# A change to a kernel

A Trainium2 kernel in raw Bass. Each change is traced through the code before it is run; then its result is given, and at the end why.

## The inputs

From the reference program:

~~~python
kernel_name = 'mk_vit_tower_postln_d1_tok_img256_r4_55465c'
~~~

The reference program's inputs, by name, type and shape:

~~~text
x: float32 [4, 1, 1024, 64]
L0_tok_d_gamma_batched: float32 [1024, 1024]
L0_tok_Wq: float32 [64, 64]
L0_tok_bq: float32 [64]
L0_tok_Wk: float32 [64, 64]
L0_tok_bk: float32 [64]
L0_tok_Wv: float32 [64, 64]
L0_tok_bv: float32 [64]
L0_tok_Wo: float32 [64, 64]
L0_tok_bo: float32 [64]
L0_tok_prelu_a: float32 []
L0_attn_W_in: float32 [64, 256]
L0_attn_b_in: float32 [256]
L0_attn_W_conv: float32 [128, 128]
L0_attn_b_conv: float32 [128]
L0_attn_A_log: float32 [128, 16]
L0_attn_W_bc: float32 [128, 32]
L0_attn_b_bc: float32 [32]
L0_attn_W_dt: float32 [128, 128]
L0_attn_b_dt: float32 [128]
L0_attn_W_out: float32 [128, 64]
L0_attn_b_out: float32 [64]
L0_ffn_route_id: int32 [64]
L0_ffn_Wi: float32 [128, 64]
L0_ffn_bi: float32 [128]
L0_ffn_Wr: float32 [2, 16, 128, 128]
L0_ffn_br: float32 [2, 16, 128]
L0_ffn_Ws: float32 [2, 1, 128, 128]
L0_ffn_bs: float32 [2, 1, 128]
L0_ffn_Wo: float32 [64, 128]
L0_ffn_bo: float32 [64]
~~~

## The kernel

This version passes the check below. Parts that the changes do not touch are left out, as marked.

~~~python
from contextlib import ExitStack
import concourse.bass as bass
from concourse import mybir
F32 = mybir.dt.float32
BF16 = mybir.dt.bfloat16
I32 = mybir.dt.int32
ALU = mybir.AluOpType
ACT = mybir.ActivationFunctionType
AX = mybir.AxisListType
P = 128
IMAGES = 4
T = 1024
D = 64
INNER = 128
STATES = 16
HID = 128
EXPERTS = 16
LAYERS = 2
HALF = T // 2
TILES = T // P
GROUPS = 64
GROUPS_IMG = GROUPS // IMAGES
GROUP = T // GROUPS_IMG
STEPS = STATES
EPS = 1e-5
USE_Q, USE_S, USE_CONV, USE_GATE, USE_BC, USE_DT = 0, 2, 18, 20, 22, 24
WORK_USES = 26
SCORES = []
# ... lines 29 to 63 stand in the diff
for _name, _cols in PACK:
    PACK_AT[_name] = (PACK_COLS, _cols)
    PACK_COLS += _cols
PACK_FIRST = PACK_AT["ident"][0]
def vit_layer(nc, xT, gammaT, packed, routed_w, route, out):
    with ExitStack() as ctx:
        def sb(name, shape, dt=F32):
            return ctx.enter_context(nc.sbuf_tensor(name, shape, dt))
        def ps(name, shape):
            return ctx.enter_context(nc.psum_tensor(name, shape, F32))
        def sem(name):
            return ctx.enter_context(nc.semaphore(name))
        pack = sb("pack", [P, PACK_COLS])
        gam = sb("gam", [P, TILES, T])
        expert_w = sb("expert_w", [P, LAYERS, EXPERTS + 1, HID])
        group_w = sb("group_w", [P, GROUPS_IMG, LAYERS, HID])
        wvo = sb("wvo", [P, D])
        wqk = sb("wqk", [P, P])
# ... lines 82 to 100 stand in the diff
        gate = sb("gate", [P, 2, T])
        delta = sb("delta", [P, 2, T])
        u = sb("u", [P, 2, T])
        ub = sb("ub", [P, 3, T])
        h = sb("h", [P, 3, T])
        c_row = sb("c_row", [P, 4, T])
# ... lines 107 to 120 stand in the diff
        acc_r = ps("acc_r", [P, HALF])
        tail = ps("tail", [P, HALF])
        bc_dram = nc.dram_tensor("bc_dram", (IMAGES, 2 * STATES, T), F32, kind="Internal").ap()
        def const(name, rows=P, row0=0):
            at, cols = PACK_AT[name]
            return pack[row0:row0 + rows, at:at + cols]
        ident = const("ident")
# ... lines 128 to 130 left out
        s_gam = [sem(f"gamma_loaded_{j}") for j in range(TILES)]
        s_x = sem("x_loaded")
        s_route = sem("route_loaded")
        s_rw = sem("expert_weights_loaded")
        s_ones = sem("ones_row_set")
        s_wvo = sem("folded_weights_ready")
# ... lines 137 to 142 stand in the diff
        s_cw = sem("combined_weights_ready")
        s_gw = [sem(f"group_weights_loaded_{g}") for g in range(2)]
        work_full = sem("work_full")
        work_read = sem("work_read")
        tail_full = sem("tail_full")
        tail_read = sem("tail_read")
        side_full = sem("side_full")
        side_read = sem("side_read")
        v_full = sem("v_full")
        v_ready = sem("v_ready")
        gv_done = sem("mixed_used")
        prelu_part = sem("prelu_parts")
# ... lines 155 to 161 stand in the diff
        decay_ready = sem("decay_ready")
        ub_ready = sem("ub_ready")
        scan_done = sem("scan_done")
        c_loaded = [sem(f"c_row_loaded_{i}") for i in range(4)]
# ... lines 166 to 180 stand in the diff
            return [(b, m) for b, m in ((p - 2, n + STEPS), (p - 1, n)) if 0 <= b < IMAGES and m < LAST_STEPS]
        def step_of(p, n):
            head = p + 1 if p + 1 < IMAGES else None
            scan = p if 0 <= p < IMAGES else None
            return head, scan, last_steps(p, n), STEPS * p + n
        def work_use(image, use):
            return WORK_USES * image + use
        def tail_use(image, use):
            return TAIL_SETUP + TAIL_USES * image + use
# ... lines 190 to 199 stand in the diff
        def tail_taken(image, use):
            _, _, read, before = tail_at(image, use)
# ... lines 202 to 213 stand in the diff
            sp.dma_start(x_in[0:D, :], xT[0]).then_inc(s_x, 16)
            sp.dma_start(gam[:, 0, :], gammaT[0:P, :]).then_inc(s_gam[0], 16)
            for j in range(1, TILES):
                sp.dma_start(gam[:, j, :], gammaT[j * P:(j + 1) * P, :]).then_inc(s_gam[j], 16)
            sp.dma_start(expert_w[:, :, 0:EXPERTS, :], routed_w).then_inc(s_rw, 16)
            def load_c(k):
                b, n = k // STEPS, k % STEPS
                if k >= 4:
                    sp.wait_ge(hc_ready, k - 3)
                sp.dma_start(c_row[:, k % 4, :], bc_dram[b, STATES + n, :].partition_broadcast(P))\
                    .then_inc(c_loaded[k % 4], 16)
            def load_b(k):
                b, n = k // STEPS, k % STEPS
                if n == 0:
                    sp.wait_ge(bc_stored, 16 * (b + 1))
                if k >= 3:
                    sp.wait_ge(ub_ready, k - 2)
                sp.dma_start(b_row[:, k % 3, :], bc_dram[b, n, :].partition_broadcast(P)).then_inc(b_loaded[k % 3], 16)
# ... lines 232 to 238 left out
            for p in PHASES:
                for n in range(STEPS):
                    head, scan, last, k = step_of(p, n)
                    if head is not None and n == 11 and head + 1 < IMAGES:
                        sp.wait_ge(work_full, work_use(head, USE_CONV))
                        sp.dma_start(x_in[0:D, :], xT[head + 1]).then_inc(s_x, 16)
                    if head is not None and n == 14:
                        sp.wait_ge(work_read, work_use(head, USE_BC) + 2)
                        sp.dma_start(bc_dram[head], mixed[0:2 * STATES, 0, :]).then_inc(bc_stored, 16)
# ... lines 248 to 251 left out
                    for b, m in last:
                        if m < 8:
                            if b == 0 and m == 0:
                                sp.wait_ge(s_rt, 5)
# ... lines 256 to 263 stand in the diff
                                    .then_inc(stored, 16)
            sp.wait_ge(stored, 32 * IMAGES)
        @block.tensor
        def _(pe):
            def warm_up(bank, operand, times):
                for _ in range(times):
                    nc.tensor.matmul(bank[:, 0:2 * INNER], operand[:, 0:P], operand, start=True, stop=True)
# ... lines 271 to 276 left out
            nc.tensor.matmul(tail[:, 320:321], const("w_conv"), const("b_main"), start=True, stop=True)\
                .then_inc(tail_full, 1)
            def begin_work(image, use):
                if work_use(image, use) >= 2:
                    pe.wait_ge(work_read, work_use(image, use) - 1)
            def begin_tail(image, use):
                _, _, read, before = tail_at(image, use)
# ... lines 284 to 295 left out
            def states_out(k):
# ... lines 297 to 300 left out
                for c in range(TILES):
                    mm = nc.tensor.matmul(acc_y[:, c * P:(c + 1) * P], hc[:, k % 2, c * P:(c + 1) * P], ident,
                                          start=(n == 0 and c % 4 == 0), stop=(n == STATES - 1), is_transpose=True,
                                          skip_group_check=True)
                mm.then_inc(hc_used, 1)
# ... lines 306 to 309 left out
                    pe.wait_ge(s_wvo, 1)
                project(b, USE_Q, wqk[:, :], x_in)
            def values(b):
# ... lines 313 to 319 stand in the diff
                mm.then_inc(v_full, 1)
            def head_part(b, n):
                for unit in SCORES[n - 1] if n else ():
# ... lines 323 to 325 left out
                    pe.wait_ge(work_read, work_use(b, USE_S + unit) + 1)
                    if j == 0:
                        pe.wait_ge(v_ready, b + 1)
                    for i in range(2):
                        mm = nc.tensor.matmul(acc_r[D * i:D * i + D, :], v_sb[:, j, :],
                                              mixed[:, j % 2, i * HALF:(i + 1) * HALF],
                                              start=(j == 0), stop=(j == TILES - 1), skip_group_check=True)
                    mm.then_inc(gv_done, 1)
# ... lines 334 to 350 left out
            def conv_product(b):
                warm_up(work, gam[:, 0, 0:2 * INNER], 3)
                pe.wait_ge(h_ready, b + 1)
# ... lines 354 to 356 left out
            def head_late(b, n):
# ... lines 358 to 361 left out
                if n == 11:
                    pe.wait_ge(work_read, work_use(b, USE_CONV) + 2)
                    project(b, USE_BC, const("w_bc"), xc)
            def head_early(b, n):
                if n == 12:
                    project(b, USE_DT, const("w_dt"), xc)
            def last_part(b, n, half_step):
# ... lines 369 to 378 stand in the diff
                    i = use - USE_YT
                    pe.wait_ge(y_read, b + 1)
# ... lines 381 to 398 stand in the diff
                    layer, i = (use - USE_L1) // 2, (use - USE_L1) % 2
                    if layer == 0:
                        pe.wait_ge(s_gw[i], 16 * 8 * (b + 1))
                    for g in range(8 * i, 8 * i + 8):
# ... lines 403 to 414 stand in the diff
            for p in PHASES:
                for n in range(STEPS):
                    head, scan, last, k = step_of(p, n)
                    for b, m in last:
# ... lines 419 to 423 left out
                    if head is not None:
                        head_part(head, n)
                    for b, m in last:
                        last_part(b, m, LATE)
# ... lines 428 to 444 stand in the diff
            act.dma_start(pack[:, 0:PACK_FIRST], packed[:, 0:PACK_FIRST]).then_inc(s_pack, 16)
            act.dma_start(pack[:, PACK_FIRST:], packed[:, PACK_FIRST:]).then_inc(s_pack2, 16)
            act.preload_act_table_set("natural_log_exp_and_others")
# ... lines 448 to 457 stand in the diff
                    act.wait_ge(scan_done, k)
                nc.scalar.activation(decay[:, :], delta[:, b % 2, :], ACT.Exp, scale=neg_a[:, n:n + 1])\
                    .then_inc(decay_ready, 1)
            def halves(b, use, dst, func, **kw):
                for i in range(2):
                    act.wait_ge(work_full, work_use(b, use + i) + 1)
                    nc.scalar.activation(dst[:, i * HALF:(i + 1) * HALF], work[:, i * HALF:(i + 1) * HALF], func, **kw)\
                        .then_inc(work_read, 1)
            def gates(b):
                if b >= 2:
                    act.wait_ge(*tail_taken(b - 2, USE_YT + 1))
                halves(b, USE_GATE, gate[:, b % 2, :], ACT.Silu, bias=const("b_gate"))
                act.preload_act_table_set("natural_log_exp_and_others")
            def queries(b):
                halves(b, USE_Q, qT, ACT.Copy)
            def head_part(b, n):
                if n == 0:
# ... lines 475 to 520 stand in the diff
                    nc.scalar.activation(f[:, i * HALF:(i + 1) * HALF], bank[:, :], ACT.Relu, bias=const("b_i"))\
                        .then_inc(tail_taken(b, use)[0], 1)
                if use in (USE_L2, USE_L2 + 1):
                    layer, i = 1, use - USE_L2
                    act.wait_ge(*tail_filled(b, use))
                    for g in range(8 * i, 8 * i + 8):
                        op = nc.scalar.activation(f[:, g * GROUP:(g + 1) * GROUP],
                                                  bank[:, (g % 8) * GROUP:(g % 8 + 1) * GROUP], ACT.Relu,
                                                  bias=group_b[:, layer, GROUPS_IMG * b + g:GROUPS_IMG * b + g + 1])
                    op.then_inc(tail_taken(b, use)[0], 1)
            queries(0)
# ... lines 532 to 542 stand in the diff
                        last_part(b, m, EARLY)
                    if head is not None:
                        head_part(head, n)
# ... lines 546 to 552 left out
        def _(pool):
            def combine_weights():
                pool.wait_ge(s_pack2, 16)
                for layer in range(LAYERS):
                    at = PACK_AT["w_s"][0] + layer * HID
# ... lines 558 to 561 left out
                for layer in range(LAYERS):
                    w = expert_w[:, layer, 0:EXPERTS, :]
                    nc.gpsimd.tensor_tensor(w, w, expert_w[:, layer, EXPERTS, :].unsqueeze(1)
                                            .broadcast_to([P, EXPERTS, HID]), ALU.add).then_inc(s_cw, 1)
                pool.wait_ge(s_cw, 2)
                pool.sem_inc(s_cw, 1)
            def drive(k):
                b, n = k // STEPS, k % STEPS
                if n == 0:
                    pool.wait_ge(u_ready, b + 1)
# ... lines 572 to 576 left out
            def weigh(k):
                pool.wait_ge(scan_done, k + 1)
                pool.wait_ge(c_loaded[k % 4], 16 * (k // 4 + 1))
                if k >= 2:
# ... lines 581 to 602 stand in the diff
                        combine_weights()
        @block.vector
        def _(dve):
            nc.vector.memset(w_mc[:, :, :], 0.0).then_inc(s_mc0, 1)
            nc.vector.memset(x_in[D:P, :], 0.0).then_inc(s_ones, 1)
            dve.wait_ge(s_ones, 1)
            nc.vector.memset(x_in[D:D + 1, :], 1.0).then_inc(s_ones, 1)
            dve.wait_ge(tail_full, 1)
            dve.wait_ge(s_pack, 16)
            nc.vector.tensor_copy(wqk[:, :], tail[:, D:D + P]).then_inc(s_wvo, 1)
            nc.vector.tensor_copy(wvo[:, :], tail[:, 0:D]).then_inc(s_wvo, 1)
# ... lines 614 to 617 left out
            nc.vector.tensor_tensor(b_mc[:, :], tail[:, 320:321], const("b_conv"), ALU.add).then_inc(s_wvo, 1)
# ... lines 619 to 622 left out
            def routes():
# ... lines 624 to 627 left out
                nc.vector.tensor_scalar(onehot[:, :], route_f[:, :], const("expert", EXPERTS), None, ALU.is_equal)\
# ... lines 629 to 631 left out
                nc.vector.scalar_tensor_tensor(out=route_ok[:, 1, :], in0=route_f[0:1, :], scalar=float(EXPERTS - 1),
                                               in1=route_ok[:, 0, :], op0=ALU.is_le, op1=ALU.mult).then_inc(s_rt, 1)
# ... lines 634 to 638 left out
                nc.vector.tensor_scalar(route_x[:, :], route_ok[:, 0, :], float(EXPERTS), None, ALU.add)\
                    .then_inc(s_rt, 1)
            def group_bias():
# ... lines 642 to 650 stand in the diff
                if k >= 3:
                    dve.wait_ge(hc_ready, k - 2)
                nc.vector.tensor_tensor_scan(h[:, k % 3, :], decay[:, :], ub[:, k % 3, :], 0.0,
                                             ALU.mult, ALU.add).then_inc(scan_done, 1)
            def head_part(b, n):
                for unit in SCORES[n]:
                    j, i = unit // 2, unit % 2
                    at = slice(i * HALF, (i + 1) * HALF)
                    if b == 0:
                        dve.wait_ge(s_gam[j], 16)
                    dve.wait_ge(work_full, work_use(b, USE_S + unit) + 1)
                    if b and unit == 0:
                        dve.wait_ge(bc_stored, 16 * b)
                    if b and unit == 2:
                        dve.wait_ge(u_ready, b)
                    if TILES * b + j >= 2 and i == 0:
                        dve.wait_ge(gv_done, TILES * b + j - 1)
# ... lines 668 to 724 stand in the diff
                if use in (USE_YT, USE_YT + 1):
                    at = slice((use - USE_YT) * HALF, (use - USE_YT + 1) * HALF)
                    dve.wait_ge(*tail_filled(b, use))
# ... lines 728 to 741 stand in the diff
                    for g in range(8 * i, 8 * i + 8):
                        at = GROUPS_IMG * b + g
                        op = nc.vector.tensor_scalar(f[:, g * GROUP:(g + 1) * GROUP],
# ... lines 745 to 778 stand in the diff
                        head_part(head, n)
                    if scan is not None:
                        scan_step(k)
                    if head is None:
                        for b, m in last:
                            last_part(b, m, EARLY)
                    for b, m in last:
# ... lines 786 to 793 stand in the diff
                        routes()
                    if p == -1 and n == 13:
                        group_bias()
def kernel(**inputs):
# ... lines 798 to 802 left out
    att = {n[len("L0_attn_"):]: v for n, v in a.items() if n.startswith("L0_attn_")}
    ffn = {n[len("L0_ffn_"):]: v for n, v in a.items() if n.startswith("L0_ffn_")}
    packed = np.zeros((P, PACK_COLS), np.float32)
    def place(name, value, row0=0, col0=0):
        at = PACK_AT[name][0] + col0
        packed[row0:row0 + value.shape[0], at:at + value.shape[1]] = value
# ... lines 809 to 822 left out
    for i in range(4):
        place("w_bc", att["W_bc"], 0, 2 * STATES * i)
        place("b_bc", att["b_bc"][:, None], 2 * STATES * i)
# ... lines 826 to 838 stand in the diff
        place("w_s", ffn["Ws"][layer, 0].T, 0, HID * layer)
    place("expert", np.arange(EXPERTS, dtype=np.float32)[:, None])
# ... lines 841 to 854 left out
~~~

## The check

Each version is built for the chip and then run in the instruction-level simulator with its race detector on. The run must end, and the outputs must be finite and agree with the reference within bounds. A version can fail by a data race, a semaphore race, a deadlock, NaN or inf, wrong values, a read of memory that it has not written, or a refusal by the build. The simulator fills memory that was never written with NaN and refuses most reads of bytes that still belong to an earlier tile. The race detector takes semaphore waits and drains, with what follows from them, as order. Queue order serves between TensorE's matmuls and transposes, except in the row-tile case below; on another engine it does not order a compute instruction's write after an earlier compute instruction's read, whatever the distance. It also counts as data races, when nothing orders them, two engines on one PSUM bank and 32-partition quadrant, reads included; two matmuls from different row tiles of one tiling mode into one bank and quadrant; and two Pool instructions in which different Q7 cores both read or both write the same 16 partitions, the cores being counted from each operand's start partition. A wait on an engine's compute instruction covers its earlier compute instructions. Most reads of SBUF or PSUM bytes last written under another tensor's name are refused, padding included.

## Change 1, to the kernel above

~~~diff
--- before.py
+++ after.py
@@ -29,35 +29,32 @@
 for _count in (0, 2, 2, 2, 2, 2, 2, 2, 2, 0, 0, 0, 0, 0, 0, 0):
     _first = sum(len(x) for x in SCORES)
     SCORES.append(range(_first, _first + _count))
-USE_YT, USE_OUT1, USE_X1, USE_H1, USE_F0, USE_L1, USE_L2, USE_OUT2 = 0, 2, 3, 4, 5, 7, 9, 11
-TAIL_USES = 12
+USE_YT, USE_OUT1, USE_VAR1, USE_F0, USE_L1, USE_L2, USE_OUT2, USE_VAR2, USE_ROWS = 0, 2, 3, 4, 6, 8, 10, 11, 12
+TAIL_USES = 13
 TAIL_SETUP = 2
 EARLY, LATE = 0, 1
 TAIL_AT = {
-    (2, LATE): USE_YT, (3, LATE): USE_YT + 1, (4, LATE): USE_OUT1, (5, LATE): USE_X1, (9, LATE): USE_H1,
-    (11, LATE): USE_F0, (12, LATE): USE_F0 + 1, (13, LATE): USE_L1, (14, LATE): USE_L1 + 1,
-    (15, LATE): USE_L2, (16, LATE): USE_L2 + 1, (17, LATE): USE_OUT2,
+    (2, LATE): USE_YT, (3, LATE): USE_YT + 1, (4, LATE): USE_OUT1, (5, LATE): USE_VAR1,
+    (7, LATE): USE_F0, (8, LATE): USE_F0 + 1, (9, LATE): USE_L1, (10, LATE): USE_L1 + 1,
+    (11, LATE): USE_L2, (12, LATE): USE_L2 + 1, (13, LATE): USE_OUT2, (14, LATE): USE_VAR2, (16, LATE): USE_ROWS,
 }
 TAIL_FROM = {
-    USE_OUT1: (USE_YT, USE_YT + 1), USE_X1: (USE_OUT1,), USE_F0: (USE_H1,), USE_F0 + 1: (USE_H1,),
-    USE_L1: (USE_F0,), USE_L1 + 1: (USE_F0 + 1,), USE_L2: (USE_L1,), USE_L2 + 1: (USE_L1 + 1,),
-    USE_OUT2: (USE_L2,),
+    USE_OUT1: (USE_YT, USE_YT + 1), USE_L1: (USE_F0,), USE_L1 + 1: (USE_F0 + 1,), USE_L2: (USE_L1,),
+    USE_L2 + 1: (USE_L1 + 1,), USE_OUT2: (USE_L2, USE_L2 + 1),
 }
-LN_AT = (6, 18)
 ALONE = IMAGES - 2
 TAIL_AT_ALONE = {
-    (2, LATE): USE_YT, (3, LATE): USE_YT + 1, (4, LATE): USE_OUT1, (5, LATE): USE_X1, (9, LATE): USE_H1,
-    (10, LATE): USE_F0, (11, EARLY): USE_F0 + 1, (11, LATE): USE_L1, (12, LATE): USE_L1 + 1,
-    (13, LATE): USE_L2, (14, LATE): USE_L2 + 1, (15, LATE): USE_OUT2,
+    (2, LATE): USE_YT, (3, EARLY): USE_YT + 1, (4, LATE): USE_OUT1, (5, LATE): USE_VAR1,
+    (7, EARLY): USE_F0, (7, LATE): USE_F0 + 1, (8, LATE): USE_L1, (9, LATE): USE_L1 + 1,
+    (10, LATE): USE_L2, (11, LATE): USE_L2 + 1, (12, LATE): USE_OUT2, (13, LATE): USE_VAR2, (15, LATE): USE_ROWS,
 }
-LN_AT_ALONE = (6, 16)
-LAST_STEPS = LN_AT[1] + 4
+LAST_STEPS = 19
 PACK = [
     ("wqb", P), ("wkb", P), ("wvb", P), ("wo_tok", D), ("w_main_t", 2 * D), ("w_conv", INNER), ("b_main", 1),
-    ("b_conv", 1), ("bo_tok", 1), ("prelu_a", 1), ("a_log", STATES),
+    ("b_conv", 1), ("bo_tok", 1), ("prelu_a", 1), ("eps", 1), ("a_log", STATES),
     ("ident", P), ("w_gate", 2 * INNER), ("b_gate", 1), ("w_bc", 4 * 2 * STATES), ("b_bc", 1),
-    ("w_dt", INNER), ("b_dt", 1), ("w_out", D), ("b_out", 1), ("w_i", HID), ("b_i", 1),
-    ("w_o", D), ("b_o", D), ("b_r", LAYERS * HID), ("b_s", LAYERS), ("w_s", LAYERS * HID), ("expert", 1),
+    ("w_dt", INNER), ("b_dt", 1), ("w_out_t", INNER), ("b_out", 1), ("w_i", HID), ("b_i", 1),
+    ("w_o_t", HID), ("b_o", 1), ("centre", P), ("average", P), ("b_r", LAYERS * HID), ("b_s", LAYERS), ("w_s", LAYERS * HID), ("expert", 1),
 ]
 PACK_AT = {}
 PACK_COLS = 0
@@ -82,19 +79,20 @@
         w_mc = sb("w_mc", [P, 2, INNER])
         b_mc = sb("b_mc", [P, 1])
         neg_a = sb("neg_a", [P, STATES])
+        neg_ba = sb("neg_ba", [P, 2])
         route_i = sb("route_i", [EXPERTS, GROUPS], I32)
         route_f = sb("route_f", [EXPERTS, GROUPS])
         onehot = sb("onehot", [EXPERTS, GROUPS])
         route_ok = sb("route_ok", [1, 2, GROUPS])
         route_x = sb("route_x", [1, GROUPS], I32)
         group_b = sb("group_b", [P, LAYERS, GROUPS])
-        ln_s = sb("ln_s", [P, 5, TILES])
+        w_out_c = sb("w_out_c", [P, D])
+        w_o_c = sb("w_o_c", [P, D])
+        b_c = sb("b_c", [P, 2])
         x_in = sb("x_in", [P, T])
         qT = sb("qT", [P, T])
-        sp_pos = sb("sp_pos", [P, T])
         v_sb = sb("v_sb", [P, TILES, D])
         mixed = sb("mixed", [P, 2, T])
-        pre = sb("pre", [P, 2, HALF])
         hT = sb("hT", [P, 2, HALF])
         bc = mixed[:, 0, :]
         xc = mixed[:, 1, :]
@@ -107,14 +105,13 @@
         b_row = sb("b_row", [P, 3, T])
         hc = sb("hc", [P, 2, T])
         y_t = sb("y_t", [P, T])
-        h1T = y_t[:, 0:HALF]
         ln_x = sb("ln_x", [P, HALF])
         ln_q = sb("ln_q", [P, HALF])
-        h1 = sb("h1", [P, HALF])
-        h1b = sb("h1b", [P, HALF])
+        h1T = sb("h1T", [P, HALF])
+        ln_y = sb("ln_y", [P, HALF])
+        res = sb("res", [P, HALF])
         f = sb("f", [P, T])
         yg = f
-        res = ln_q
         acc_y = ps("acc_y", [P, T])
         decay = ps("decay", [P, T])
         work = ps("work", [P, T])
@@ -137,6 +134,7 @@
         s_mc0 = sem("conv_weights_zeroed")
         s_ea = sem("exp_a_ready")
         s_na = sem("neg_a_ready")
+        s_neg = sem("negative_bias_and_slope_ready")
         s_rt = sem("route_steps")
         s_ri = sem("route_or_none_ready")
         s_ws = sem("shared_weights_ready")
@@ -155,7 +153,6 @@
         h_ready = sem("h_ready")
         bc_stored = sem("bc_stored")
         sp_step = sem("softplus_steps")
-        sp_pos_ready = sem("softplus_positive_ready")
         delta_ready = sem("delta_ready")
         u_ready = sem("u_ready")
         b_loaded = [sem(f"b_row_loaded_{i}") for i in range(3)]
@@ -166,15 +163,10 @@
         hc_ready = sem("hc_ready")
         hc_used = sem("hc_used")
         y_read = sem("y_read")
-        ln_sum = sem("ln_sum")
-        ln_cent = sem("ln_centred")
         ln_sq = sem("ln_squared")
-        ln_var = sem("ln_variance")
-        ln_std = sem("ln_variance_eps")
         ln_log = sem("ln_log_steps")
-        ln_pow = sem("ln_scale_ready")
         ln_out = sem("ln_out")
-        h1b_ready = sem("h1_with_bias")
+        rows_ready = sem("rows_ready")
         stored = sem("out_stored")
         PHASES = range(-1, IMAGES + 2)
         def last_steps(p, n):
@@ -190,10 +182,9 @@
         def tail_at(image, use):
             if image < ALONE:
                 return tail[:, :], tail_full, tail_read, tail_use(image, use)
-            before = TAIL_USES // 2 * (image - ALONE) + use // 2
             if use % 2 == 0:
-                return tail[:, :], tail_full, tail_read, tail_use(ALONE, 0) + before
-            return work[:, 0:HALF], side_full, side_read, before
+                return tail[:, :], tail_full, tail_read, tail_use(ALONE, 0) + 7 * (image - ALONE) + use // 2
+            return work[:, 0:HALF], side_full, side_read, 6 * (image - ALONE) + use // 2
         def tail_filled(image, use):
             _, full, _, before = tail_at(image, use)
             return full, before + 1
@@ -202,12 +193,11 @@
             return read, before + 1
         def tail_to_fill(image, n, half_step):
             return (TAIL_AT if image < ALONE else TAIL_AT_ALONE).get((n, half_step))
-        def ln_at(image):
-            return LN_AT if image < ALONE else LN_AT_ALONE
         def tail_to_read(image, n, half_step):
             return tail_to_fill(image, n, EARLY) if half_step == LATE else tail_to_fill(image, n - 1, LATE)
-        def bcast(ap, shape):
-            return ap.unsqueeze(2).broadcast_to(shape)
+        def norm_to_apply(image, n, half_step):
+            use = tail_to_read(image, n, EARLY) if half_step == LATE else tail_to_read(image, n - 1, LATE)
+            return use if use in (USE_VAR1, USE_VAR2) else None
         block = ctx.enter_context(nc.Block())
         @block.sync
         def _(sp):
@@ -256,8 +246,8 @@
                                 sp.wait_ge(s_cw, 3)
                             load_group(b, 2 * m)
                             load_group(b, 2 * m + 1)
-                        if m == ln_at(b)[1] + 3:
-                            sp.wait_ge(ln_out, 2 * b + 2)
+                        if m == LAST_STEPS - 1:
+                            sp.wait_ge(rows_ready, b + 1)
                             for i in range(2):
                                 sp.dma_start(out[b, i * HALF:(i + 1) * HALF, :].rearrange("(c t) d -> t c d", t=P),
                                              res[:, :].rearrange("p (c i d) -> p i c d", d=D, i=2)[:, i, :, :])\
@@ -313,7 +303,7 @@
                 if b == 0:
                     pe.wait_ge(s_wvo, 2)
                 else:
-                    pe.wait_ge(prelu_part, 2 * b)
+                    pe.wait_ge(h_ready, b)
                 for c in range(TILES):
                     mm = nc.tensor.matmul(acc_r[:, c * D:(c + 1) * D], x_in[:, c * P:(c + 1) * P],
                                           wvo[:, :], start=True, stop=True)
@@ -369,10 +359,6 @@
                 use = tail_to_fill(b, n, half_step)
                 if use is None:
                     return
-                if b == IMAGES - 1 and use == USE_H1:
-                    warm_up(decay, gam[:, 0, 0:2 * INNER], 7)
-                if b == IMAGES - 1 and use == USE_OUT2:
-                    warm_up(decay, gam[:, 0, 0:2 * INNER], 2)
                 begin_tail(b, use)
                 bank = tail_at(b, use)[0]
                 if use in (USE_YT, USE_YT + 1):
@@ -381,18 +367,17 @@
                     for c in range(4 * i, 4 * i + 4):
                         mm = nc.tensor.transpose(bank[:, (c % 4) * P:(c % 4 + 1) * P], y_t[:, c * P:(c + 1) * P], ident)
                 elif use == USE_OUT1:
+                    nc.tensor.matmul(bank[:, :], const("centre"), hT[:, b % 2, :], start=True, stop=False,
+                                     skip_group_check=True)
                     for i in range(2):
-                        mm = nc.tensor.matmul(bank[D * i:D * i + D, :], const("w_out"), yg[:, i * HALF:(i + 1) * HALF],
-                                              start=True, stop=True, skip_group_check=True)
-                elif use == USE_X1:
-                    for c in range(TILES // 2):
-                        mm = nc.tensor.transpose(bank[:, c * P:(c + 1) * P], yg[:, c * P:(c + 1) * P], ident)
-                elif use == USE_H1:
-                    pe.wait_ge(ln_out, 2 * b + 1)
-                    for c in range(TILES // 2):
-                        mm = nc.tensor.transpose(bank[:, c * P:(c + 1) * P], h1[:, c * P:(c + 1) * P], ident)
+                        mm = nc.tensor.matmul(bank[D * i:D * i + D, :], w_out_c[:, :], yg[:, i * HALF:(i + 1) * HALF],
+                                              start=False, stop=True, skip_group_check=True)
+                elif use in (USE_VAR1, USE_VAR2):
+                    pe.wait_ge(ln_sq, 2 * b + (1 if use == USE_VAR1 else 2))
+                    mm = nc.tensor.matmul(bank[:, :], const("average"), ln_q[:, :], start=True, stop=True)
                 elif use in (USE_F0, USE_F0 + 1):
                     i = use - USE_F0
+                    pe.wait_ge(ln_out, 2 * b + 1)
                     mm = nc.tensor.matmul(bank[:, :], const("w_i", D, D * i), h1T[D * i:D * i + D, :],
                                           start=True, stop=True)
                 elif use in (USE_L1, USE_L1 + 1, USE_L2, USE_L2 + 1):
@@ -403,12 +388,15 @@
                         mm = nc.tensor.matmul(bank[:, (g % 8) * GROUP:(g % 8 + 1) * GROUP], group_w[:, g, layer, :],
                                               f[:, g * GROUP:(g + 1) * GROUP], start=True, stop=True)
                 elif use == USE_OUT2:
-                    for c in range(TILES):
-                        if b >= ALONE and c == (TILES // 2 if b == IMAGES - 1 else 0):
-                            pe.wait_ge(*tail_taken(b, USE_L2 + 1))
-                        at = (2 * (c % 4) + c // 4) * D
-                        mm = nc.tensor.matmul(bank[:, at:at + D], f[:, c * P:(c + 1) * P], const("w_o"),
-                                              start=True, stop=True)
+                    nc.tensor.matmul(bank[:, :], const("centre"), h1T[:, :], start=True, stop=False,
+                                     skip_group_check=True)
+                    for i in range(2):
+                        mm = nc.tensor.matmul(bank[D * i:D * i + D, :], w_o_c[:, :], f[:, i * HALF:(i + 1) * HALF],
+                                              start=False, stop=True, skip_group_check=True)
+                elif use == USE_ROWS:
+                    pe.wait_ge(ln_out, 2 * b + 2)
+                    for c in range(TILES // 2):
+                        mm = nc.tensor.transpose(bank[:, c * P:(c + 1) * P], ln_y[:, c * P:(c + 1) * P], ident)
                 mm.then_inc(tail_filled(b, use)[0], 1)
             queries(0)
             values(0)
@@ -428,17 +416,21 @@
                     if head is not None:
                         scores(head, n)
                         head_late(head, n)
-                    if n == STEPS - 2 and p + 2 < IMAGES:
+                    if n == STEPS - 1 and p + 2 < IMAGES:
                         queries(p + 2)
-                    if n == (STEPS - 2 if p == -1 else STEPS - 1) and p + 2 < IMAGES:
                         values(p + 2)
                     if p == -1 and n == 13:
                         pe.wait_ge(s_rt, 2)
                         pe.wait_ge(tail_read, 1)
                         for layer in range(LAYERS):
-                            mm = nc.tensor.matmul(tail[:, layer * GROUPS:(layer + 1) * GROUPS],
+                            nc.tensor.matmul(tail[:, layer * GROUPS:(layer + 1) * GROUPS],
                                                   const("b_r", EXPERTS)[:, layer * HID:(layer + 1) * HID],
                                                   onehot[:, :], start=True, stop=True)
+                        centre64 = const("centre", D)[:, 0:D]
+                        nc.tensor.matmul(tail[:, 128:192], const("w_out_t", D), centre64, start=True, stop=True)
+                        nc.tensor.matmul(tail[:, 192:256], const("w_o_t", D), centre64, start=True, stop=True)
+                        nc.tensor.matmul(tail[:, 256:257], const("centre"), const("b_out"), start=True, stop=True)
+                        mm = nc.tensor.matmul(tail[:, 257:258], const("centre"), const("b_o"), start=True, stop=True)
                         mm.then_inc(tail_full, 1)
         @block.scalar
         def _(act):
@@ -448,10 +440,12 @@
             act.dma_start(route_i[:, :], route.partition_broadcast(EXPERTS)).then_inc(s_route, 16)
             act.wait_ge(s_pack, 16)
             nc.scalar.activation(neg_a[:, :], const("a_log"), ACT.Exp).then_inc(s_ea, 1)
+            at = PACK_AT["bo_tok"][0]
+            nc.scalar.activation(neg_ba[:, :], pack[:, at:at + 2], ACT.Copy, scale=-1.0).then_inc(s_neg, 1)
             def decay_of(k):
                 b, n = k // STEPS, k % STEPS
                 if n == 0:
-                    act.wait_ge(delta_ready, b + 1)
+                    act.wait_ge(delta_ready, 2 * b + 2)
                     if b == 0:
                         act.wait_ge(s_na, 1)
                 if k:
@@ -475,46 +469,67 @@
                     act.wait_ge(v_full, b + 1)
                     nc.scalar.activation(v_sb[:, :, :], acc_r[:, :].rearrange("p (c d) -> p c d", d=D), ACT.Copy)\
                         .then_inc(v_ready, 1)
+                if n == 9:
+                    act.wait_ge(gv_done, TILES * (b + 1))
+                    if b >= 2:
+                        act.wait_ge(*tail_filled(b - 2, USE_OUT1))
+                    nc.scalar.activation(hT[:, b % 2, :], acc_r[:, :], ACT.Relu, bias=const("bo_tok"))\
+                        .then_inc(prelu_part, 1)
+                    if b == 0:
+                        act.wait_ge(s_neg, 1)
+                    nc.scalar.activation(acc_r[:, :], acc_r[:, :], ACT.Relu, bias=neg_ba[:, 0:1], scale=-1.0)\
+                        .then_inc(prelu_part, 1)
                 if n == 10:
                     act.preload_act_table_set("silu_and_others")
                     if b == 0:
                         act.wait_ge(s_wvo, 5)
                         act.wait_ge(s_pack2, 16)
                     halves(b, USE_CONV, xc, ACT.Silu, bias=b_mc[:, :])
+                    gates(b)
+                if n == 12:
+                    halves(b, USE_BC, bc, ACT.Identity, bias=const("b_bc"))
                 if n == 13:
                     if b >= 2:
                         act.wait_ge(decay_ready, STEPS * (b - 1))
+                        act.wait_ge(u_ready, b - 1)
                     for i in range(2):
-                        act.wait_ge(sp_pos_ready, 2 * b + i + 1)
+                        act.wait_ge(work_full, work_use(b, USE_DT + i) + 1)
                         at = slice(i * HALF, (i + 1) * HALF)
                         nc.scalar.activation(delta[:, b % 2, at], work[:, at], ACT.Abs, bias=const("b_dt"))\
-                            .then_inc(work_read, 1)
-                    act.wait_ge(work_read, work_use(b, USE_DT) + 2)
+                            .then_inc(sp_step, 1)
+                        nc.scalar.activation(work[:, at], work[:, at], ACT.Relu, bias=const("b_dt"))\
+                            .then_inc(sp_step, 1)
+                    act.wait_ge(sp_step, 6 * b + 4)
                     nc.scalar.activation(delta[:, b % 2, :], delta[:, b % 2, :], ACT.Exp, scale=-1.0)\
                         .then_inc(sp_step, 1)
             def last_part(b, n, half_step):
                 if (n, half_step) == (1, LATE):
                     act.wait_ge(hc_used, STEPS * (b + 1))
                     nc.scalar.activation(y_t[:, :], acc_y[:, :], ACT.Copy).then_inc(y_read, 1)
-                if half_step == LATE and n in ln_at(b):
-                    if n == ln_at(b)[0]:
-                        act.wait_ge(*tail_taken(b, USE_X1))
-                    else:
-                        act.wait_ge(ln_cent, b + 1)
+                use = tail_to_read(b, n, half_step)
+                bank = None if use is None else tail_at(b, use)[0]
+                if use in (USE_OUT1, USE_OUT2):
+                    count = 2 * b + (use == USE_OUT2)
+                    act.wait_ge(*tail_filled(b, use))
+                    if count:
+                        act.wait_ge(ln_out, count)
+                    bias = b_c[:, 0:1] if use == USE_OUT1 else b_c[:, 1:2]
+                    nc.scalar.activation(ln_q[:, :], bank[:, :], ACT.Square, bias=bias).then_inc(ln_sq, 1)
+                    nc.scalar.activation(ln_x[:, :], bank[:, :], ACT.Identity, bias=bias)\
+                        .then_inc(tail_taken(b, use)[0], 1)
+                if use in (USE_VAR1, USE_VAR2):
+                    count = 2 * b + (use == USE_VAR2)
+                    act.wait_ge(*tail_filled(b, use))
+                    nc.scalar.activation(bank[:, :], bank[:, :], ACT.Ln, bias=const("eps")).then_inc(ln_log, 1)
+                    act.wait_ge(ln_log, 2 * count + 1)
+                    nc.scalar.activation(bank[:, :], bank[:, :], ACT.Exp, scale=-0.5).then_inc(ln_log, 1)
+                if use == USE_ROWS:
+                    act.wait_ge(*tail_filled(b, use))
                     if b:
                         act.wait_ge(stored, 32 * b)
-                    nc.scalar.activation(ln_q[:, :], ln_x[:, :], ACT.Square).then_inc(ln_sq, 1)
-                if half_step == EARLY and n - 2 in ln_at(b):
-                    count = 2 * b + ln_at(b).index(n - 2)
-                    act.wait_ge(ln_std, count + 1)
-                    nc.scalar.activation(ln_s[:, 3, :], ln_s[:, 2, :], ACT.Ln).then_inc(ln_log, 1)
-                    act.wait_ge(ln_log, 2 * count + 1)
-                    nc.scalar.activation(ln_s[:, 3, :], ln_s[:, 3, :], ACT.Exp, scale=-0.5).then_inc(ln_log, 1)
-                use = tail_to_read(b, n, half_step)
-                bank = None if use is None else tail_at(b, use)[0]
-                if use == USE_H1:
-                    act.wait_ge(*tail_filled(b, use))
-                    nc.scalar.activation(h1T, bank[:, :], ACT.Copy).then_inc(tail_taken(b, use)[0], 1)
+                    nc.scalar.activation(res[:, :], bank[:, :], ACT.Copy).then_inc(rows_ready, 1)
+                    act.wait_ge(rows_ready, b + 1)
+                    act.sem_inc(tail_taken(b, use)[0], 1)
                 if use in (USE_F0, USE_F0 + 1):
                     i = use - USE_F0
                     act.wait_ge(*tail_filled(b, use))
@@ -532,11 +547,9 @@
             for p in PHASES:
                 for n in range(STEPS):
                     head, scan, last, k = step_of(p, n)
-                    if head is not None and n == 11:
-                        gates(head)
                     if head is not None and n == 14:
                         b = head
-                        act.wait_ge(sp_step, 2 * b + 1)
+                        act.wait_ge(sp_step, 6 * b + 5)
                         nc.scalar.activation(delta[:, b % 2, :], delta[:, b % 2, :], ACT.Ln, bias=1.0)\
                             .then_inc(sp_step, 1)
                     for b, m in last:
@@ -581,22 +594,11 @@
                     pool.wait_ge(hc_used, k - 1)
                 nc.gpsimd.tensor_tensor(hc[:, k % 2, :], h[:, k % 3, :], c_row[:, k % 4, :], ALU.mult)\
                     .then_inc(hc_ready, 1)
-            def last_part(b, n):
-                if n == 10:
-                    pool.wait_ge(ln_out, 2 * b + 1)
-                    if b:
-                        pool.wait_ge(*tail_taken(b - 1, USE_OUT2))
-                    nc.gpsimd.tensor_tensor(h1b[:, :].rearrange("p (c d) -> p c d", d=D),
-                                            h1[:, :].rearrange("p (c d) -> p c d", d=D),
-                                            const("b_o").unsqueeze(1).broadcast_to([P, TILES, D]), ALU.add)\
-                        .then_inc(h1b_ready, 1)
             for p in PHASES:
                 for n in range(STEPS):
                     head, scan, last, k = step_of(p, n)
                     if 0 <= k - 1 < STEPS * IMAGES:
                         weigh(k - 1)
-                    for b, m in last:
-                        last_part(b, m)
                     if 0 <= k + 1 < STEPS * IMAGES:
                         drive(k + 1)
                     if p == -1 and n == 10:
@@ -642,9 +644,11 @@
                 dve.wait_ge(tail_full, 2)
                 for layer in range(LAYERS):
                     at = PACK_AT["b_s"][0] + layer
-                    op = nc.vector.tensor_scalar(group_b[:, layer, :], tail[:, layer * GROUPS:(layer + 1) * GROUPS],
+                    nc.vector.tensor_scalar(group_b[:, layer, :], tail[:, layer * GROUPS:(layer + 1) * GROUPS],
                                                  pack[:, at:at + 1], None, ALU.add)
-                op.then_inc(tail_read, 1)
+                nc.vector.tensor_copy(w_out_c[:, :], tail[:, 128:192])
+                nc.vector.tensor_copy(w_o_c[:, :], tail[:, 192:256])
+                nc.vector.tensor_copy(b_c[:, :], tail[:, 256:258]).then_inc(tail_read, 1)
             def scan_step(k):
                 dve.wait_ge(ub_ready, k + 1)
                 dve.wait_ge(decay_ready, k + 1)
@@ -668,57 +672,17 @@
                     nc.vector.tensor_tensor(mixed[:, j % 2, at], gam[:, j, at], work[:, at], ALU.mult)\
                         .then_inc(work_read, 1)
             def prelu(b):
-                dve.wait_ge(gv_done, TILES * (b + 1))
-                for i, op in enumerate((ALU.min, ALU.max)):
-                    nc.vector.tensor_scalar(pre[:, i, :], acc_r[:, :], const("bo_tok"), 0.0, ALU.add, op)\
-                        .then_inc(prelu_part, 1)
                 dve.wait_ge(prelu_part, 2 * b + 2)
-                if b >= 2:
-                    dve.wait_ge(*tail_taken(b - 2, USE_OUT1))
-                nc.vector.scalar_tensor_tensor(out=hT[:, b % 2, :], in0=pre[:, 0, :], scalar=const("prelu_a"),
-                                               in1=pre[:, 1, :], op0=ALU.mult, op1=ALU.add).then_inc(h_ready, 1)
-            def states(b):
+                nc.vector.scalar_tensor_tensor(out=hT[:, b % 2, :], in0=acc_r[:, :], scalar=neg_ba[:, 1:2],
+                                               in1=hT[:, b % 2, :], op0=ALU.mult, op1=ALU.add).then_inc(h_ready, 1)
+            def step_sizes(b):
+                dve.wait_ge(sp_step, 6 * b + 6)
                 for i in range(2):
-                    dve.wait_ge(work_full, work_use(b, USE_BC + i) + 1)
-                    dve.wait_ge(work_read, work_use(b, USE_BC + i))
                     at = slice(i * HALF, (i + 1) * HALF)
-                    nc.vector.tensor_scalar(bc[:, at], work[:, at], const("b_bc"), None, ALU.add).then_inc(work_read, 1)
-            def step_sizes(b):
-                if b:
-                    dve.wait_ge(delta_ready, b)
-                for i in range(2):
-                    dve.wait_ge(work_full, work_use(b, USE_DT + i) + 1)
-                    at = slice(i * HALF, (i + 1) * HALF)
-                    nc.vector.tensor_scalar(sp_pos[:, at], work[:, at], const("b_dt"), 0.0, ALU.add, ALU.max)\
-                        .then_inc(sp_pos_ready, 1)
-            def rows(ap):
-                return ap.rearrange("p (c d) -> p c d", d=D)
-            def norm(count, part, dst, src=None):
-                x3 = rows(ln_x[:, :])
-                if part == 0:
-                    nc.vector.tensor_reduce(ln_s[:, 0, :], src, AX.X, ALU.add).then_inc(ln_sum, 1)
-                    dve.wait_ge(ln_sum, count + 1)
-                    nc.vector.scalar_tensor_tensor(out=x3, in0=bcast(ln_s[:, 0, :], [P, TILES, D]), scalar=-1.0 / D,
-                                                   in1=src, op0=ALU.mult, op1=ALU.add)\
-                        .then_inc(tail_taken(count // 2, USE_X1)[0] if count % 2 == 0 else ln_cent, 1)
-                if part == 1:
-                    dve.wait_ge(ln_sq, count + 1)
-                    nc.vector.tensor_reduce(ln_s[:, 1, :], rows(ln_q[:, :]), AX.X, ALU.add).then_inc(ln_var, 1)
-                    dve.wait_ge(ln_var, count + 1)
-                    nc.vector.tensor_scalar(ln_s[:, 2, :], ln_s[:, 1, :], 1.0 / D, EPS, ALU.mult, ALU.add)\
-                        .then_inc(ln_std, 1)
-                if part == 2:
-                    v, r, t = ln_s[:, 2, :], ln_s[:, 3, :], ln_s[:, 4, :]
-                    dve.wait_ge(ln_log, 2 * count + 2)
-                    nc.vector.tensor_tensor(t, r, r, ALU.mult).then_inc(ln_pow, 1)
-                    dve.wait_ge(ln_pow, 3 * count + 1)
-                    nc.vector.scalar_tensor_tensor(out=t, in0=t, scalar=-0.5, in1=v, op0=ALU.mult, op1=ALU.mult)\
-                        .then_inc(ln_pow, 1)
-                    dve.wait_ge(ln_pow, 3 * count + 2)
-                    nc.vector.scalar_tensor_tensor(out=r, in0=t, scalar=1.5, in1=r, op0=ALU.add, op1=ALU.mult)\
-                        .then_inc(ln_pow, 1)
-                    dve.wait_ge(ln_pow, 3 * count + 3)
-                    nc.vector.tensor_tensor(dst, x3, bcast(ln_s[:, 3, :], [P, TILES, D]), ALU.mult).then_inc(ln_out, 1)
+                    nc.vector.tensor_tensor(delta[:, b % 2, at], work[:, at], delta[:, b % 2, at], ALU.add)\
+                        .then_inc(delta_ready, 1)
+                dve.wait_ge(delta_ready, 2 * b + 2)
+                dve.sem_inc(work_read, 2)
             def last_part(b, n, half_step):
                 use = tail_to_read(b, n, half_step)
                 bank = None if use is None else tail_at(b, use)[0]
@@ -728,14 +692,6 @@
                     dve.wait_ge(work_read, work_use(b, USE_GATE) + 2)
                     nc.vector.tensor_tensor(yg[:, at], gate[:, b % 2, at], bank[:, :], ALU.mult)\
                         .then_inc(tail_taken(b, use)[0], 1)
-                if use == USE_OUT1:
-                    dve.wait_ge(*tail_filled(b, use))
-                    nc.vector.scalar_tensor_tensor(out=yg[:, 0:HALF], in0=bank[:, :], scalar=const("b_out"),
-                                                   in1=hT[:, b % 2, :], op0=ALU.add, op1=ALU.add)\
-                        .then_inc(tail_taken(b, use)[0], 1)
-                if use == USE_X1:
-                    dve.wait_ge(*tail_filled(b, use))
-                    norm(2 * b, 0, None, rows(bank[:, :]))
                 if use in (USE_L1, USE_L1 + 1):
                     i = use - USE_L1
                     dve.wait_ge(*tail_filled(b, use))
@@ -745,34 +701,22 @@
                                                      bank[:, (g % 8) * GROUP:(g % 8 + 1) * GROUP],
                                                      group_b[:, 0, at:at + 1], 0.0, ALU.add, ALU.max)
                     op.then_inc(tail_taken(b, use)[0], 1)
-                if use == USE_OUT2:
-                    dve.wait_ge(*tail_filled(b, use))
-                    dve.wait_ge(h1b_ready, b + 1)
-                    nc.vector.tensor_tensor(ln_x[:, :], bank[:, :], h1b[:, :], ALU.add)\
-                        .then_inc(tail_taken(b, use)[0], 1)
-                    dve.wait_ge(*tail_taken(b, use))
-                    norm(2 * b + 1, 0, None, rows(ln_x[:, :]))
-                if (n, half_step) == (ln_at(b)[0] + 1, LATE):
-                    norm(2 * b, 1, None)
-                if (n, half_step) == (ln_at(b)[0] + 3, EARLY):
-                    if b:
-                        dve.wait_ge(h1b_ready, b)
-                    norm(2 * b, 2, rows(h1[:, :]))
-                if (n, half_step) == (ln_at(b)[1] + 1, LATE):
-                    norm(2 * b + 1, 1, None)
-                if (n, half_step) == (ln_at(b)[1] + 3, EARLY):
-                    norm(2 * b + 1, 2, rows(res[:, :]))
+                use = norm_to_apply(b, n, half_step)
+                if use is not None:
+                    count = 2 * b + (use == USE_VAR2)
+                    bank = tail_at(b, use)[0]
+                    dve.wait_ge(ln_log, 2 * count + 2)
+                    if use == USE_VAR1 and b:
+                        dve.wait_ge(*tail_filled(b - 1, USE_OUT2))
+                    if use == USE_VAR2 and b:
+                        dve.wait_ge(*tail_filled(b - 1, USE_ROWS))
+                    nc.vector.tensor_tensor(h1T[:, :] if use == USE_VAR1 else ln_y[:, :], ln_x[:, :], bank[:, :],
+                                            ALU.mult).then_inc(ln_out, 1)
+                    dve.wait_ge(ln_out, count + 1)
+                    dve.sem_inc(tail_taken(b, use)[0], 1)
             for p in PHASES:
                 for n in range(STEPS):
                     head, scan, last, k = step_of(p, n)
-                    if head is not None and n == 12:
-                        states(head)
-                    if head is not None and n == 13:
-                        step_sizes(head)
-                    if head is not None and n == 15:
-                        dve.wait_ge(sp_step, 2 * head + 2)
-                        nc.vector.tensor_tensor(delta[:, head % 2, :], delta[:, head % 2, :], sp_pos[:, :], ALU.add)\
-                            .then_inc(delta_ready, 1)
                     if head is not None:
                         for b, m in last:
                             last_part(b, m, EARLY)
@@ -786,8 +730,10 @@
                         last_part(b, m, LATE)
                     if head is not None and n == 9:
                         prelu(head)
+                    if head is not None and n == 14:
+                        step_sizes(head)
                     if head is not None and n == 15:
-                        dve.wait_ge(delta_ready, head + 1)
+                        dve.wait_ge(delta_ready, 2 * head + 2)
                         nc.vector.tensor_tensor(u[:, head % 2, :], delta[:, head % 2, :], xc, ALU.mult)\
                             .then_inc(u_ready, 1)
                     if p == -1 and n == 1:
@@ -826,13 +772,16 @@
     place("w_dt", att["W_dt"])
     place("b_dt", att["b_dt"][:, None])
     place("a_log", att["A_log"])
-    place("w_out", att["W_out"])
+    place("w_out_t", att["W_out"].T)
+    place("w_o_t", ffn["Wo"])
     for i in range(2):
         place("b_out", att["b_out"][:, None], D * i)
+        place("b_o", ffn["bo"][:, None], D * i)
+        place("centre", np.eye(D, dtype=np.float32) - np.float32(1.0 / D), D * i, D * i)
+        place("average", np.full((D, D), 1.0 / D, np.float32), D * i, D * i)
         place("w_i", ffn["Wi"].T, D * i)
     place("b_i", ffn["bi"][:, None])
-    place("w_o", ffn["Wo"].T)
-    place("b_o", np.broadcast_to(ffn["bo"], (P, D)))
+    place("eps", np.full((P, 1), EPS, np.float32))
     for layer in range(LAYERS):
         place("b_r", ffn["br"][layer], 0, HID * layer)
         place("b_s", ffn["bs"][layer, 0][:, None], 0, layer)
~~~

### Trace

1. Hunks in order.
 - Constants: 13 tail uses (VAR1, VAR2, ROWS new; X1, H1 gone), new schedules, LAST_STEPS 22 to 19.
 - PACK: eps, w_out_t, w_o_t, centre and average added; b_o is one column.
 - Buffers: neg_ba, w_out_c, w_o_c, b_c, h1T, ln_y and res are new; ln_s, sp_pos, pre, h1 and h1b go.
 - Semaphores: s_neg, rows_ready; several ln_* go.
 - tail_at: for the last two images, 7 even uses on tail and 6 odd on work.
 - SP: the output waits on rows_ready at m = 18.
 - PE: values(b) waits on h_ready; OUT1/OUT2 accumulate centre and w products; VAR; ROWS; queries and values both at n = 15; setup products in tail.
 - ACT: neg_ba, PReLU halves, gates right after conv, bc bias, softplus Abs and Relu in PSUM, Square/Identity, Ln/Exp in PSUM, res.
 - Pool: h1b goes.
 - DVE: group_bias copies, prelu, step_sizes, norm application.
 - Host placement.

2. Tail counts. Uses 0..12 for image < 2 all occupy tail: 13 each, in the schedule's order 0,1,2,3,4,...,12. For ALONE images, even uses 0,2,4,6,8,10,12 are 7 and odd 1,3,5,7,9,11 are 6, which matches 7 and 6. Enums: YT 0,1; OUT1 2; VAR1 3; F0 4,5; L1 6,7; L2 8,9; OUT2 10; VAR2 11; ROWS 12. Consistent.

3. Does each use give one read increment? YT: DVE. OUT1/OUT2: ACT Identity, one. VAR: dve.sem_inc after ln_out wait. F0: ACT. L1: DVE. L2: ACT. ROWS: act.sem_inc. One each. The sem_inc follows a completion wait, so it is a completion signal. For side_read and tail_read, increments come from ACT and DVE in alternation, each ordered by the next fill; closed.

4. Do last-phase images interleave on tail? last_steps(p,n) gives (p-2, n+16) if n+16 < 19 and (p-1, n). Image b's steps 16..18 coincide with image b+1's steps 0..2. Image 0 ROWS fills at (16,LATE); image 1's YT fills at (2,LATE) = image 0's step 18. ROWS is read at 17 EARLY. In order. Image 2 ROWS at 15; image 3 YT at 2. In order. The b=1 to b=2 boundary uses tail_use(2,0)=2+26=28, in order.

5. Side uses the work bank's first half for images 2 and 3. Image 2's last part runs in p=3, with head = None as p+1=4; scan p=3. So work is free of heads, after the last head's work uses. Does the first side use wait for work_read of the last head? DT reads of work by step_sizes(3) in p=2 end with sem_inc(work_read,2) after delta_ready. begin_tail's lines are partly left out; they existed before for the same bank. YT+1 for image 2 follows y_read(3), after scan of image 2, not evidently after step_sizes(3); but PE's begin_work or the omitted begin_tail decides. In addition ACT's decay for image 3 follows delta_ready 8, and image 2's step 3 comes in p=3 where the PE has issued states_out for image 3, dependent on decay; that chain orders it anyway.

6. Work counters. WORK_USES is 26: Q 0,1; S 2..17; CONV 18,19; GATE 20,21; BC 22,23; DT 24,25. Work reads: BC through halves by ACT, 2; DT by dve.sem_inc(work_read,2). begin_work waits work_use-1, i.e. all uses but the last one read, as there are two halves of work. With DT's +2 delivered at once after both reads, does any waiter need +1 between? The second DT half needs work_read 26b+24, given by BC. The next Q needs 26(b+1)-1: fine. PE fills DT at n=12 after BC waits; ACT reads GATE at n=10.
 GATE: PE order in head_late: conv, gate, BC, with DT in head_early at 12. gates before n=11: ACT waits for work_full of GATE at n=10, but PE's gate product sits at omitted lines. Does PE depend on an ACT action queued after? PE's BC at n=11 waits CONV reads. The gate product, from hT, needs the CONV halves' progress. ACT at n=10 blocks until PE issues GATE, at head_late n=10 or so; PE between might wait on states_out(k) hc, which needs decay from ACT. ACT decay_of for step k+1 placement is omitted (lines 546-552). A skew of one or two steps is absorbed by the lookahead where decay is issued; one decay buffer makes decay(k+1) wait scan_done(k+1). PE's states_out lags Pool's hc, so PE at step n needs only earlier scans, already decayed by ACT. PE therefore reaches head_late n=10 with only earlier-step ACT work. Closes provided GATE is at 10 or 11's head part with states of k no later; gates formerly ran at the top of ACT n=11, the same point but for ACT's scan at n=10 in between.

7. That in-between decay is the question: if PE's GATE fill is at head_late(n=10), it precedes states of step 11. PE at step n=10 would need hc for about k-2 or earlier, whose decay was issued at ACT step ≤ 9 or so. No cycle is shown by printed lines.

8. Step 13 softplus. ACT reads work for Abs, then Relu in place in work, both on ACT with sp_step; a PSUM write by ACT after ACT's own read of the same bytes: the Abs read precedes the Relu write without a wait. The check says queue order on a non-TensorE engine does not order a write after an earlier read. In Relu the writer itself reads work in the same place. Abs reads work[:, at]; Relu writes work[:, at]; no wait on sp_step between them. The only waits between are work_full ahead of the Abs. For i = 0: Abs, inc sp_step; Relu immediately; no wait. That is a write after read on ACT with no order.

9. The same pattern elsewhere: PReLU. First activation reads acc_r to hT; the second reads and writes acc_r in place. For b=0 only s_neg is awaited, which covers the earlier neg_ba op, not the hT one. Again a write after an earlier read by the same engine, unordered.10. Is there an ordering line that closes step 9? hT's op increments prelu_part to 2b+1, but the only printed wait on prelu_part is DVE's `2 * b + 2`, which comes after both. ACT itself waits on nothing past that op. For b=0 `act.wait_ge(s_neg, 1)` covers instructions up to neg_ba, issued long before. For b=1..3 there is not even that. The Trainium skill describes ScalarE's queue as strict FIFO, yet strict issue does not state that the earlier read has completed, and the check's rule leaves a write after an earlier read unordered on such an engine. The kernel's own Ln/Exp pair in the VAR use, by contrast, places `act.wait_ge(ln_log, 2 * count + 1)` between two in-place operations.

11. Step 8 is likewise not closed: `act.wait_ge(sp_step, 6 * b + 4)` comes after both halves.

12. Other places. VAR: Ln and Exp in place are separated; DVE reads after ln_log 2*count+2. OUT1 on a shared bank: Square and Identity both read, the refill waits for the Identity, which covers the Square. ln_x overwritten for count waits ln_out(count), which covers the multiplication that read it; ln_q's average product precedes that. res: write waits stored 32b. OUT1's group: centre on all 128 columns with start, then two quadrant-pair adds without start; bits set by the first, so adds are right. Bias: b_c = centre times bias, broadcast over both halves. Algebra of PReLU: relu(x+b) − a·relu(−x−b); neg_ba columns come from adjacent bo_tok and prelu_a, correct. Softplus: relu(x) + ln(1+exp(−|x|)), correct. w_out_c = W_out.T-transposed by centre, correct shape 128×64.

13. group_bias: tail columns 0..127, 128..257 within 512; read by DVE with one increment covering earlier ops. Its DVE readers of w_out_c are PE, whose begin_tail waits tail_read 2. w_mc and similar regions are untouched.

14. Forecast: two unordered write-after-read pairs on ScalarE in PSUM, the first in acc_r at p = −1, n = 9, present for every image on every schedule. Values look right, and no cycle follows from the printed lines. The expected failure is a data race on acc_r between the hT read and the in-place Relu, with the Abs/Relu pair on work next.

Verdict before the run: it fails with a data race (chance of passing: 14 in 100).

### Result

The version passed the check. It also gave the right result on a Trainium2 chip.

## Why change 1 passed

A near version failed with a semaphore race:

~~~text
SemaphoreRace: Activation (I-2756) increments semaphore 126:work_read from 26 to 27 and is not ordered after DVE (I-3726)'s wait for it >= 26, which can be met by DVE (I-3724) (incremented it to 26) and also by this update: on hardware the wait may pass after either.
~~~

From that version to this one:

~~~diff
--- before.py
+++ after.py
@@ -446,5 +446,5 @@
                 b, n = k // STEPS, k % STEPS
                 if n == 0:
-                    act.wait_ge(delta_ready, b + 1)
+                    act.wait_ge(delta_ready, 2 * b + 2)
                     if b == 0:
                         act.wait_ge(s_na, 1)
@@ -681,7 +681,7 @@
                     at = slice(i * HALF, (i + 1) * HALF)
                     nc.vector.tensor_tensor(delta[:, b % 2, at], work[:, at], delta[:, b % 2, at], ALU.add)\
-                        .then_inc(work_read, 1)
-                dve.wait_ge(work_read, work_use(b, USE_DT) + 2)
-                dve.sem_inc(delta_ready, 1)
+                        .then_inc(delta_ready, 1)
+                dve.wait_ge(delta_ready, 2 * b + 2)
+                dve.sem_inc(work_read, 2)
             def last_part(b, n, half_step):
                 use = tail_to_read(b, n, half_step)
@@ -734,5 +734,5 @@
                         step_sizes(head)
                     if head is not None and n == 15:
-                        dve.wait_ge(delta_ready, head + 1)
+                        dve.wait_ge(delta_ready, 2 * head + 2)
                         nc.vector.tensor_tensor(u[:, head % 2, :], delta[:, head % 2, :], xc, ALU.mult)\
                             .then_inc(u_ready, 1)
~~~

The easiest place to break is the `work_read` handover after DT. For image 0 the DT halves are uses 24 and 25, so `work_read` goes from 24 to 26. PE's next fill, `queries(1)`, is use 26, and `begin_work` asks only for `work_use(image, use) - 1`, that is 25.

In the near version each DVE add incremented `work_read`, and DVE then waited for 26. One add sufficed to release PE, so ACT's Q half (likely I-2756) could also increment the counter DVE was waiting on. The message says this: the wait for `>= 26` can be met by I-3724 and also by ACT's update. The decisive rule comes from that message: a wait must not be meetable by an increment that it did not count and that is ordered neither after the wait nor after the increments it counted.

Here the adds increment `delta_ready`, whose only increments are these. `dve.wait_ge(delta_ready, 2 * b + 2)` completes both, and only then does `dve.sem_inc(work_read, 2)` release PE. DVE no longer waits on `work_read` there. ACT's decay and DVE's `u` wait for the doubled count, `2 * b + 2` and `2 * head + 2`.

The unwaited in-place ScalarE pairs on `acc_r` and `work` passed too; no printed line explains that.

The trace in hindsight. Steps 8 to 11 went wrong, and so did the forecast of step 14 that rests on them. It took two same-engine pairs, Abs then in-place Relu on `work` and Relu then in-place Relu on `acc_r`, for a data race. No wait that covers the earlier read stands between either pair, as the trace says, but the run reported no race, and the chip result was right. The check's sentence about a write after an earlier read, applied literally, disagrees with that result; why the detector accepts these pairs is not established.

Step 6 reached the real place and asked whether any waiter needs the +1 between, but not which increments could meet a wait. Setting `begin_work`'s 25 beside `dve.sem_inc(work_read, 2)`, issued after the `delta_ready` wait, would have closed it.

Step 13 misspeaks: PE, not DVE, reads `w_out_c`. Step 3's "in alternation" is not exact either: both YT uses are released by DVE and both F0 uses by ACT.

To carry over. When a change moves the release of a shared counter, list every increment that can meet each wait on it, including those the release itself enables. Completing the reads on a separate semaphore and then releasing the whole count at once removes that ambiguity here.
